# A change to a kernel

A Trainium2 kernel in raw Bass. Each change is traced through the code before it is run; then its result is given, and at the end why.

## The inputs

From the reference program:

~~~python
kernel_name = 'mk_hybrid_d1_jaxref_r8_807b40'
~~~

The reference program's inputs, by name, type and shape:

~~~text
L0_attn_a_x: float32 [2, 2048, 128]
L0_attn_a_w_qkv: float32 [128, 3072]
L0_attn_a_w_conv: float32 [16, 1, 13, 1]
L0_attn_a_w_fc: float32 [1024, 128]
L0_attn_a_b_fc: float32 [128]
L0_attn_b_W_attn: float32 [128, 384]
L0_attn_b_b_attn: float32 [384]
L0_attn_b_W_proj: float32 [128, 128]
L0_attn_b_b_proj: float32 [128]
L0_ffn_w_gate: float32 [352, 128]
L0_ffn_w_up: float32 [352, 128]
L0_ffn_w_down: float32 [128, 352]
~~~

## The kernel

This version passes the check below. Parts that the changes do not touch are left out, as marked.

~~~python
from contextlib import ExitStack
import concourse.bass as bass
from concourse import mybir
F32 = mybir.dt.float32
BF16 = mybir.dt.bfloat16
ALU = mybir.AluOpType
ACT = mybir.ActivationFunctionType
AX = mybir.AxisListType.X
P = 128
B, N = 2, 2048
NT = N // P
TILES = B * NT
H, DH, M = 16, 64, 32
# ... lines 14 to 21 left out
NG = -(-N // GRP)
NPAD = NG * GRP + 2 * HALO
HG = 4
U = HG * B
CH = H * DH // P
ITERS = 6
WN = NW * NG
LEAD = 2 * ITERS
F = 352
NWT = 6 * P + F
FK = (P, P, F - 2 * P)
BLK = 16
PN = TILES // 2
QN = TILES // 4
FILL = 4
HB, D = 16, 8
QD = 4
QW = QD * P
RG = 4
HR = HB // RG
VW = D + HR * D
# ... lines 43 to 48 stand in the diff
LIN_FILL = {27: -4, 28: -3, 29: -2, 30: -1}
TIE = 1.0 - 2.0 ** -23
SQ = (RND / 6.0) ** 0.5
def build(nc, x_d, wqkvT_d, band_d, wfc_d, bfc_d, wattn_d, battn_d, wproj_d, bproj_d,
          wg_d, wu_d, wd_d, eye_d, scaled_eye_d, tri_d, blockmask_d, headones_d, rowhead_d, valid_d, centre_d, out_d):
    with ExitStack() as ctx:
        def sb(name, shape, dt=F32):
            return ctx.enter_context(nc.sbuf_tensor(name, shape, dt))
        class Signals(dict):
            def __missing__(self, name):
                self[name] = ctx.enter_context(nc.semaphore(name))
                return self[name]
        s = Signals()
        def need(eng, name, value):
            if not (isinstance(value, int) and value <= 0):
                eng.wait_ge(s[name], value)
        X = sb("X", [P, TILES, P])
        eye_store = sb("eye", [P, P + 2])
        eye = eye_store[:, 0:P]
        stats = sb("stats", [P, TILES, 6])
        mv = sb("mv", [P, TILES, 2])
# ... lines 70 to 79 left out
        a_bd, aT_bd, wqkvT = (arena[:, k:k + n].rearrange("p (u c) -> p u c", c=P) for k, n in
                              ((NW * GRP, U * P), (NW * GRP + U * P, U * P), (B * NG * GRP, 3 * CH * P)))
# ... lines 82 to 87 left out
        sil = [xnt[:, 20 * P + k * F:20 * P + (k + 1) * F] for k in range(4)]
        wqkv, qbd1 = sb("wqkv", [P, 2 * H * DH]), sb("qbd1", [P, HR * QW])
        P3, P3T = qbd1[:, :], wqkv[:, :].rearrange("p (t c) -> p t c", c=P)
        qkM, kqM = (t[:, :].rearrange("p (h c) -> p h c", h=H) for t in (qbd1, wqkv))
# ... lines 92 to 96 left out
        G1_store = sb("G1", [P, B * HM])
        G1 = G1_store[:, :].rearrange("p (b n) -> p b n", b=B)
        hgrid = G1_store[:, 0:2 * F]
        early0, early1 = sb("early0", [P, 3 * CH * P]), sb("early1", [P, 3 * CH * P])
        wfc = early0[:, 2 * CH * P:].rearrange("p (c n) -> p c n", c=CH)
        Mh = early1[:, 0:H * P].rearrange("p (h n) -> p h n", h=H)
        G3 = early1[:, H * P:].rearrange("p (b n) -> p b n", b=B)
        blk_store = sb("blk", [P, 3 * NWT // BLK])
        a2s = sb("a2s", [P, 5, U])
        small = sb("small", [P, 4])
        row = sb("row", [1, 4])
        ones = sb("ones", [1, P])
        zT_store = sb("zT", [P, U * P])
        zT = zT_store[:, :].rearrange("p (u c) -> p u c", u=U)
        hquant = [t[:, 0:2 * F].rearrange("p (k n) -> p k n", k=2) for t in (band_store, zT_store)]
        kI = sb("kI", [P, 3, P])
        late = sb("late", [P, 3 * U * P])
        y3, y3T, W3 = (late[:, k * U * P:(k + 1) * U * P].rearrange("p (u c) -> p u c", u=U) for k in range(3))
# ... lines 115 to 118 left out
        a2 = late[:, 0:U * M].rearrange("p (u m) -> p u m", m=M)
        S1 = sb("S1", [P, NW * HM])
# ... lines 121 to 123 left out
        hmoved = [S1[:, k * 2 * F:(k + 1) * 2 * F] for k in range(2)]
        S1v, A1v = (t[0:WI, :].rearrange("p (w n) -> p w n", w=NW) for t in (S1, A1))
        r1 = sb("r1", [WI, 4, NW * H])
        wn, wq = S1[:, 0:NWT], A1[:, 0:NWT]
        kv, prod = late[:, 0:NWT], late[:, NWT:2 * NWT]
        wguT = sb("wguT", [P, 2 * F])
        wdT = sb("wdT", [P, 3, P])
        xoff = sb("xoff", [P, QD * P], BF16)
        hoff_store = sb("hoff", [P, 4 * F], BF16)
        hoff = [hoff_store[:, 2 * k * F:2 * (k + 1) * F] for k in range(2)]
# ... lines 134 to 136 left out
        hblk = [sb("hblk0", [P, 3, 2 * F // BLK]), sb("hblk1", [P, 3, 2 * F // BLK])]
# ... lines 138 to 158 left out
        ps = ctx.enter_context(nc.psum_tensor("ps", [P, 8, 512], F32))
        psf = ps[:, :, :].rearrange("p a b -> p (a b)")
        def banks(k, n, width):
            return psf[:, k * 512:(k + n) * 512].rearrange("p (u n) -> p u n", n=width)
        def quad_banks(q):
            return banks(2 * (q % 2), 2, 2 * P)
# ... lines 165 to 183 left out
        def up_banks(r, start=0, width=F):
# ... lines 185 to 191 left out
        def _(sp):
# ... lines 193 to 195 left out
            def load_qk(half):
                for k in range(2):
                    c = k * CH + half * CH // 2
                    sp.dma_start(wqkvT[:, c:c + CH // 2, :],
                                 wqkvT_d[c * P:(c + CH // 2) * P, :].rearrange("(c p) n -> p c n", p=P)).then_inc(s[f"qk_loaded{half}"], 16)
# ... lines 201 to 211 left out
            for j, w in enumerate((wg_d, wu_d)):
                sp.dma_start(wn[:, 3 * j * P:(3 * j + 2) * P].rearrange("p (c n) -> p c n", n=P),
                             w[0:2 * P, :].rearrange("(c p) n -> p c n", p=P)).then_inc(s["ffn_loaded"], 16)
                sp.dma_start(wn[0:FK[2], (3 * j + 2) * P:(3 * j + 3) * P], w[2 * P:F, :]).then_inc(s["ffn_loaded"], 16)
# ... lines 216 to 218 left out
            sp.dma_start(wqkvT[:, 2 * CH:, :], wqkvT_d[2 * CH * P:, :].rearrange("(c p) n -> p c n", p=P)).then_inc(s["a_loaded"], 16)
# ... lines 220 to 223 left out
            sp.wait_ge(s["av_done"], U)
# ... lines 225 to 238 left out
        def _(g):
# ... lines 240 to 242 left out
            def ffn(p):
# ... lines 244 to 252 left out
                def quantise_h(r):
# ... lines 254 to 259 left out
                    tt(out=blocks(hquant[k].rearrange("p k n -> p (k n)")), in0=blocks(hgrid),
                       in1=hblk[k][:, 2, :].unsqueeze(2).broadcast_to([P, 2 * F // BLK, BLK]), op=ALU.mult).then_inc(s["fh_quant"], 1)
# ... lines 262 to 274 left out
                g.memset(XNT[:, b, HALO + N:NPAD], 0.0)
            for k, c in enumerate((1e-5, -0.5, -1.0, RND * 4.0 / 3.0)):
                g.memset(lnc[:, k:k + 1], c)
            g.memset(ones[:, :], 1.0)
            g.memset(a_bd, 0.0)
            g.memset(one[:, :], 1.0).then_inc(s["filled"], 1)
            g.wait_ge(s["filled"], 1)
            def layernorm_moments(p, q):
                g.wait_ge(s["stats_done"], p * TILES + (q + 1) * QD)
                tiles = slice(q * QD, (q + 1) * QD)
                def const(k):
                    return lnc[:, k:k + 1].broadcast_to([P, QD])
                steps = ((0, mv[:, tiles, 1], const(0), ALU.add), (1, ln[:, 0, tiles], const(1), ALU.pow),
                         (2, mv[:, tiles, 0], const(2), ALU.mult), (3, ln[:, 2, tiles], ln[:, 1, tiles], ALU.mult))
                for k, (o, i0, i1, op) in enumerate(steps):
                    if k in (1, 3):
                        g.wait_ge(s["moment_step"], p * TILES + q * QD + k)
                    tt(out=ln[:, o, tiles], in0=i0, in1=i1, op=op).then_inc(s["moment_step"], 1)
            for q in range(TILES // QD):
                layernorm_moments(0, q)
            g.wait_ge(s["band_loaded"], 16 * 2)
# ... lines 296 to 301 stand in the diff
               op=ALU.mult).then_inc(s["w_quant"], 1)
            g.wait_ge(s["mh_done"], 2)
            g.memset(vbd[0], 0.0).then_inc(s["vbd_zeroed"], 1)
            def att1_scale(w):
                g.wait_ge(s["s1_scale"], w + 1)
                need(g, "conv_done", w - NW + 1)
                tt(out=A1v[:, w % NW, :].rearrange("p (h m) -> p h m", m=M), in0=S1v[:, w % NW, :].rearrange("p (h m) -> p h m", m=M),
                   in1=r1[:, 3, w % NW * H:(w % NW + 1) * H].unsqueeze(2).broadcast_to([WI, H, M]),
                   op=ALU.mult).then_inc(s["a1_done"], 1)
            def bfc_add(q):
                tt(out=X[:, q * QD:(q + 1) * QD, :], in0=X[:, q * QD:(q + 1) * QD, :],
                   in1=bfc[:, :].unsqueeze(1).broadcast_to([P, QD, P]), op=ALU.add).then_inc(s["bfc_added"], 1)
            g.wait_ge(s["wT_done"], 1)
            g.wait_ge(s["bfc_loaded"], 16)
            for w in range(B * WN):
                att1_scale(w)
                if w >= LEAD and w % NW == 0:
                    bfc_add((w - LEAD) // NW)
            g.wait_ge(s["w3_done"], 5)
            g.memset(vbd[1], 0.0).then_inc(s["vbd_zeroed"], 1)
            (step0, finish0), (step1, _) = ffn(0), ffn(1)
            def lin_bias(q):
                g.wait_ge(s["lin_xb_done"], q + 1)
                tt(out=X[:, q * QD:(q + 1) * QD, :], in0=X[:, q * QD:(q + 1) * QD, :],
                   in1=bproj[:, :].unsqueeze(1).broadcast_to([P, QD, P]), op=ALU.add).then_inc(s["lin_bias_added"], 1)
# ... lines 327 to 381 left out
        def _(a):
# ... lines 383 to 389 left out
                    last = act(XN[:, t, :], X[:, t, :], ACT.Identity, scale=rstd[:, t:t + 1], bias=shift[:, t:t + 1])
                last.then_inc(s["xn_act"], 1)
            def xnT_copy(q):
                b, t = divmod(q * QD, NT)
                a.wait_ge(s["xnT_done"], q + 1)
                act(xl[:, b, t // 2 * 4:t // 2 * 4 + 2 * QD].rearrange("p (t k) -> p t k", k=2), quad_banks(q)[:, :, P:P + 2],
                    ACT.Copy).then_inc(s["xl_copied"], 1)
                act(XNT[:, b, HALO + t * P:HALO + (t + QD) * P].rearrange("p (k c) -> p k c", c=P), quad_banks(q)[:, :, 0:P],
                    ACT.Copy).then_inc(s["xnT_copied"], 1)
            def product_copy(t, g):
                a.wait_ge(s["pairs_done"], g + 1)
                act(t[:, g % 4 * 4:g % 4 * 4 + 4, :], banks(pair_bank(g), 1, P), ACT.Copy).then_inc(s["pairs_copied_act"], 1)
            def g_copy(t, k, bank):
                a.wait_ge(s["g_done"], k + 1)
                act(t[:, :, k % 2 * HM // 2:(k % 2 + 1) * HM // 2].rearrange("p b (h m) -> p b h m", m=M),
                    ps[:, bank, :].rearrange("p (h b m) -> p b h m", b=B, m=M), ACT.Copy,
                    scale=DH ** -0.5 / SEG).then_inc(s["g_copied"], 1)
            for q in range(QN):
                normalise_tiles(q)
                if q > 0:
# ... lines 410 to 437 stand in the diff
                    a.wait_ge(s["norm_copied"], 1)
                act(y[:, 4 * hf:4 * hf + 4, :], banks(hf, 1, P), ACT.Copy, scale=0.25 if i else small[:, 2:3]).then_inc(s["y_copied"], 1)
            def att1_exp(w):
                a.wait_ge(s["s1_shifted"], w + 1)
                act(S1v[:, w % NW, :], S1v[:, w % NW, :], ACT.Exp).then_inc(s["s1_exp"], 1)
            def att1_copy(w):
# ... lines 444 to 455 stand in the diff
                    newton_y(i + 1, 0)
                att1_exp(2 * i + 1)
                if i + 1 < ITERS:
                    newton_y(i + 1, 1)
                if i > 0:
                    att1_copy(2 * i - 1)
            def att3_exp(n):
                b = n % B
                a.wait_ge(s["s3_max"], n + 1)
                act(P3, psf[:, 0:N], ACT.Exp, bias=m3[:, 0, b:b + 1],
                    accum_out=m3[:, 1, b:b + 1]).then_inc(s["s3_exp"], 1)
            def att3_copies(n):
                for k in (1, 3):
                    a.wait_ge(s["p3T_done"], 4 * n + k + 1)
                    act(P3T[:, 4 * k:4 * k + 4, :], banks(5, 1, P), ACT.Copy).then_inc(s["p3T_copied_act"], 1)
            def att3_value(n):
                a.wait_ge(s["av_done"], n + 1)
                a.wait_ge(s["s3_recip"], n + 1)
                act(y3[:, unit(n)[2], :], ps[:, 6, 0:P], ACT.Copy, scale=m3[:, 2, n % B:n % B + 1]).then_inc(s["y3_done"], 1)
            def w3_copy(b, k):
                a.wait_ge(s["w3_done"], 3 * b + k + 1)
                act(of_batch((y3T, Fv, W3)[k], b), banks(W3_BANKS[b][k], 1, P), ACT.Copy).then_inc(s["w3_copied"], 1)
            a.wait_ge(s["g_copied"], 4)
            for n in range(U):
# ... lines 480 to 488 left out
                if n == U - 1:
                    w3_copy(0, 0)
                att1_copy(w - 1)
                if n == U - 1:
# ... lines 493 to 497 left out
            att3_value(U - 1)
# ... lines 499 to 502 left out
            def ffn(p):
# ... lines 504 to 512 left out
                def xT_copy(q):
# ... lines 514 to 516 left out
                    act(xT[q % 2], ps[:, x_bank(q), :].rearrange("p (k c) -> p k c", k=QD), ACT.Copy).then_inc(s["fx_T_copied"], 1)
                def silu(t):
# ... lines 519 to 521 left out
                    act(sil[t % 4], ps[:, GATE_BANK, 0:F], ACT.Silu).then_inc(s["f_silu"], 1)
                def hT_copy(r):
                    n = ffn_pairs(p, r)
                    need(a, "f_down", n - 1)
                    for k in range(2):
                        a.wait_ge(s["fh_T"], 2 * n + k + 1)
                        act(hT[r % 2][:, k, :, :], ps[:, T_BANK + k, 0:3 * P].rearrange("p (c n) -> p c n", c=3),
                            ACT.Copy).then_inc(s["fh_T_copied"], 1)
                def down_copy(r):
                    n = ffn_pairs(p, r)
                    a.wait_ge(s["f_down"], n + 1)
                    act(X[:, 2 * r:2 * r + 2, :], ps[:, T_BANK + 1, 0:2 * P].rearrange("p (k c) -> p k c", k=2), ACT.Copy).then_inc(s["f_x_done"], 1)
# ... lines 534 to 576 left out
            def lin_xbT(q):
                a.wait_ge(s["lin_xT_done"], q + 1)
                need(a, "lin_v_done", q)
                act(xbT, ps[:, turn_bank(q), :], ACT.Copy).then_inc(s["lin_xbT_copied"], 1)
# ... lines 581 to 588 left out
            def lin_pk(q):
                a.wait_ge(s["lin_pkT_done"], q + 1)
                need(a, "lin_state_added", lin_states((q - 1) * QD))
                act(pk[q % 2], ps[:, FRONT_A, :].rearrange("p (k c) -> p k c", c=P), ACT.Copy).then_inc(s["lin_pk_copied"], 1)
            def lin_spread(q):
                a.wait_ge(s["lin_rden_done"], q + 1)
                need(a, "lin_rdenT_done", q)
                act(rdenB.rearrange("p (k h i) -> p k h i", k=QD, i=D), rden.unsqueeze(3).broadcast_to([P, QD, HB, D]),
                    ACT.Copy).then_inc(s["lin_rden_spread"], 1)
            def lin_raw(n):
                a.wait_ge(s["lin_s23_done"], n + 1)
                need(a, "lin_masked_pool", n)
                act(raw.rearrange("p (a n) -> p a n", a=2), ps[:, SCORE_BANK + 2:SCORE_BANK + 4, :], ACT.Copy).then_inc(s["lin_raw_copied"], 1)
            def lin_yT(n):
                a.wait_ge(s["lin_num_done"], n + 1)
                need(a, "lin_proj_done", n - 1)
                act(ynT[n % 2], ps[:, NUM_BANK, 0:P], ACT.Copy).then_inc(s["lin_yT_copied"], 1)
# ... lines 606 to 652 left out
        def _(v):
            tt, ts, stt = nc.vector.tensor_tensor, nc.vector.tensor_scalar, nc.vector.scalar_tensor_tensor
            reduce, copy, recip = nc.vector.tensor_reduce, nc.vector.tensor_copy, nc.vector.reciprocal
# ... lines 656 to 659 left out
            def normalise_tile(q):
                v.wait_ge(s["moment_step"], (q + 1) * QD)
                t = q * QD + 3
                ts(out=XN[:, t, :], in0=X[:, t, :], scalar1=rstd[:, t:t + 1], scalar2=shift[:, t:t + 1],
                   op0=ALU.mult, op1=ALU.add).then_inc(s["xn_dve"], 1)
            def product_copy(t, g):
                v.wait_ge(s["pairs_done"], g + 1)
                copy(out=t[:, g % 4 * 4:g % 4 * 4 + 4, :], in_=banks(pair_bank(g), 1, P)).then_inc(s["pairs_copied_dve"], 1)
# ... lines 668 to 671 left out
                if q > 0:
                    normalise_tile(q - 1)
            product_copy(kqM, 0)
            product_copy(kqM, 1)
            normalise_tile(QN - 1)
            product_copy(kqM, 2)
            product_copy(kqM, 3)
            v.wait_ge(s["ffn_loaded"], 16 * 5)
            def by_block(t):
                return t.rearrange("p (k j) -> p k j", j=BLK)
            reduce(out=blk[:, 0, :], in_=by_block(wn), axis=AX, op=ALU.max, apply_absolute_value=True).then_inc(s["w_chain"], 1)
            v.wait_ge(s["w_chain"], 1)
            ts(out=blk[:, 2, :], in0=blk[:, 0, :], scalar1=1.0 / 6.0, scalar2=1e-12, op0=ALU.mult,
               op1=ALU.max).then_inc(s["w_chain"], 1)
            v.wait_ge(s["w_chain"], 2)
            recip(out=blk[:, 1, :], in_=blk[:, 2, :]).then_inc(s["w_chain"], 1)
            v.wait_ge(s["w_chain"], 3)
            stt(out=by_block(kv), in0=by_block(wn), scalar=TIE, in1=blk[:, 1, :].unsqueeze(2).broadcast_to([P, NWT // BLK, BLK]),
                op0=ALU.mult, op1=ALU.mult).then_inc(s["w_chain"], 1)
            product_copy(qkM, 4)
            v.wait_ge(s["w_abs"], 1)
# ... lines 693 to 699 stand in the diff
            v.wait_ge(s["a2_chain"], 1)
            tt(out=a2[:, :, :], in0=scores2, in1=a2s[:, 0, :].unsqueeze(2).broadcast_to([P, U, M]),
               op=ALU.subtract).then_inc(s["a2_shifted"], 1)
            v.wait_ge(s["a2_exp"], 1)
            reduce(out=a2s[:, 1, :], in_=a2[:, :, :], axis=AX, op=ALU.add).then_inc(s["a2_chain"], 1)
            v.wait_ge(s["a2_chain"], 2)
            recip(out=a2s[:, 2, :], in_=a2s[:, 1, :]).then_inc(s["a2_chain"], 1)
            v.wait_ge(s["a2_chain"], 3)
            v.wait_ge(s["filled"], 1)
            for c in range(4):
                k = slice(32 * c, 32 * c + 32)
                last = tt(out=a_bd[k, :, 32 * c:32 * c + 32], in0=a2[k, :, :], in1=a2s[k, 2, :].unsqueeze(2).broadcast_to([32, U, M]),
                          op=ALU.mult)
            last.then_inc(s["abd_done"], 1)
# ... lines 714 to 723 stand in the diff
            reduce(out=row[:, 0:2], in_=ps[0:1, 2, 0:2 * P].rearrange("p (k n) -> p k n", n=P), axis=AX,
                   op=ALU.max).then_inc(s["a2_chain"], 1)
            v.wait_ge(s["a2_chain"], 6)
            tt(out=row[:, 2:3], in0=row[:, 0:1], in1=row[:, 1:2], op=ALU.mult).then_inc(s["a2_chain"], 1)
            v.wait_ge(s["a2_chain"], 7)
            recip(out=row[:, 3:4], in_=row[:, 2:3]).then_inc(s["norm_done"], 1)
            v.wait_ge(s["norm_spread"], 1)
            copy(out=small[:, 2:3], in_=ps[:, 2, 2 * P:2 * P + 1]).then_inc(s["norm_copied"], 1)
            v.wait_ge(s["norm_copied"], 1)
            ts(out=zT[:, :, :], in0=a_bd, scalar1=small[:, 2:3], scalar2=None, op0=ALU.mult).then_inc(s["z0_done"], 1)
            v.wait_ge(s["consts_loaded"], 16 * 4)
            def att1_heads(t):
                return t.rearrange("p (h m) -> p h m", m=M)
            def att1_row(k, w):
                return r1[:, k, w % NW * H:(w % NW + 1) * H]
            def att1_shift(w):
                scores = att1_heads(ps[0:WI, score_bank(w), :])
                v.wait_ge(s["s1_done"], w + 1)
                reduce(out=att1_row(0, w), in_=scores, axis=AX, op=ALU.max).then_inc(s["s1_max"], 1)
                v.wait_ge(s["s1_max"], w + 1)
                need(v, "a1_done", w - NW + 1)
                tt(out=att1_heads(S1v[:, w % NW, :]), in0=scores, in1=att1_row(0, w).unsqueeze(2).broadcast_to([WI, H, M]),
                   op=ALU.subtract).then_inc(s["s1_shifted"], 1)
            def att1_sum(w):
                v.wait_ge(s["s1_exp"], w + 1)
                reduce(out=att1_row(1, w), in_=att1_heads(S1v[:, w % NW, :]), axis=AX, op=ALU.add).then_inc(s["s1_sum"], 1)
                v.wait_ge(s["s1_sum"], w + 1)
                edge = w % WN in (0, WN - 1)
                recip(out=att1_row(2 if edge else 3, w), in_=att1_row(1, w)).then_inc(s["s1_recip" if edge else "s1_scale"], 1)
                if edge:
                    v.wait_ge(s["s1_recip"], w // WN * 2 + w % WN // (WN - 1) + 1)
                    ts(out=att1_row(3, w), in0=att1_row(2, w), scalar1=valid[:, w % WN:w % WN + 1], scalar2=None,
                       op0=ALU.mult).then_inc(s["s1_scale"], 1)
            def newton_first(i):
                for hf in range(2):
                    v.wait_ge(s["y_copied"], 2 * i + hf + 1)
                    tt(out=t1[:, 4 * hf:4 * hf + 4, :], in0=kI[:, 0, :].unsqueeze(1).broadcast_to([P, 4, P]),
                       in1=y[:, 4 * hf:4 * hf + 4, :], op=ALU.subtract).then_inc(s["poly0"], 1)
            def newton_poly(i, stage, done):
                for hf in range(2):
                    v.wait_ge(s[done], 2 * i + hf + 1)
                    tt(out=t1[:, 4 * hf:4 * hf + 4, :], in0=kI[:, stage, :].unsqueeze(1).broadcast_to([P, 4, P]),
                       in1=banks(4 + hf, 1, P), op=ALU.subtract).then_inc(s[f"poly{stage}"], 1)
            def newton_zT(i):
                for hf in range(2):
                    v.wait_ge(s["zT_done"], 2 * i + hf + 1)
# ... lines 770 to 779 stand in the diff
                att1_sum(2 * i + 1)
                newton_zT(i)
            def att3_max(n):
                v.wait_ge(s["s3_done"], n + 1)
                reduce(out=m3[:, 0, n % B:n % B + 1], in_=psf[:, 0:N], axis=AX, op=ALU.max, negate=True).then_inc(s["s3_max"], 1)
            def att3_copies(n):
                for k in (0, 2):
                    v.wait_ge(s["p3T_done"], 4 * n + k + 1)
                    ts(out=P3T[:, 4 * k:4 * k + 4, :], in0=banks(4, 1, P), scalar1=1.0, scalar2=None,
                       op0=ALU.mult).then_inc(s["p3T_copied_dve"], 1)
                v.wait_ge(s["s3_exp"], n + 1)
                need(v, "y3_done", n - 1)
                recip(out=m3[:, 2, n % B:n % B + 1], in_=m3[:, 1, n % B:n % B + 1]).then_inc(s["s3_recip"], 1)
            for n in range(U):
                w = LEAD + NW * n
                if n > 0:
                    att1_sum(w - 1)
                att3_max(n)
                att1_shift(w)
                att1_sum(w)
                att3_copies(n)
                att1_shift(w + 1)
                att1_sum(w + 1)
                att1_shift(w + 2)
            att1_sum(B * WN - 1)
            def att_out(n):
                v.wait_ge(s["att_out_done"], n + 1)
                tt(out=X[:, n, :], in0=ps[:, OUT_BANK + n % 2, 0:P], in1=X[:, n, :], op=ALU.add).then_inc(s["att_x_done"], 1)
            def ffn(p):
# ... lines 809 to 820 left out
                def largest_x(q):
                    r = 2 * q - FILL
                    return up_banks(r, F, QD * P // BLK)[:, 1, :] if r >= 0 else xblk[:, 0, :]
                def largest_h(r):
                    return up_banks(r, F, 2 * F // BLK)[:, 0, :]
                def x_blocks():
                    return ps[:, X_BANK:X_BANK + 1, :]
                def absmax_x(q):
                    n = ffn_quads(p, q)
                    v.wait_ge(s["fx_norm"], n + 1)
                    reduce(out=largest_x(q).unsqueeze(1), in_=blocks(x_blocks()), axis=AX, op=ALU.max,
# ... lines 832 to 838 left out
                def move_x(q):
# ... lines 840 to 842 left out
                    tt(out=xmoved, in0=ps[:, X_BANK, :], in1=xoff[:, :], op=ALU.add).then_inc(s["fx_moved"], 1)
                def gated(r):
                    v.wait_ge(s["f_silu"], ffn_tiles(p, 2 * r + 2))
                    v.wait_ge(s["f_up"], ffn_tiles(p, 2 * r + 2))
                    k = 20 * P + 2 * F * (r % 2)
                    tt(out=up_banks(r), in0=up_banks(r), in1=pair(xnt[:, k:k + 2 * F]), op=ALU.mult).then_inc(s["f_h"], 1)
                def absmax_h(r):
                    v.wait_ge(s["f_h"], ffn_pairs(p, r + 1))
                    reduce(out=pair(largest_h(r)), in_=blocks(up_banks(r)), axis=AX, op=ALU.max,
                           apply_absolute_value=True).then_inc(s["fh_absmax"], 1)
                def ratio_h(r):
                    n = ffn_pairs(p, r)
                    v.wait_ge(s["fh_inverse"], n + 1)
                    stt(out=blocks(up_banks(r)), in0=blocks(up_banks(r)), scalar=TIE,
                        in1=pair(hblk[r % 2][:, 1, :]).unsqueeze(3).broadcast_to([P, 2, F // BLK, BLK]), op0=ALU.mult,
                        op1=ALU.mult).then_inc(s["fh_ratio"], 1)
                def move_h(r):
# ... lines 860 to 862 left out
                    tt(out=pair(hmoved[r % 2]), in0=up_banks(r), in1=pair(hoff[r % 2][:, :]), op=ALU.add).then_inc(s["fh_moved"], 1)
# ... lines 864 to 894 left out
            def lin_phi(q):
                v.wait_ge(s["lin_eq_capped"], q + 1)
                need(v, "lin_qk_done", q - 1)
                stt(out=phq[q % 2], in0=ps[:, FRONT_B, :], scalar=bias_qk[:, 2:3], in1=eq, op0=ALU.add,
# ... lines 899 to 901 left out
                stt(out=phk[q % 2], in0=ps[:, FRONT_A, :], scalar=bias_qk[:, 3:4], in1=ek, op0=ALU.add,
                    op1=ALU.max).then_inc(s["lin_phk_done"], 1)
            def lin_scan(q):
# ... lines 905 to 909 left out
                nc.vector.tensor_tensor_scan(out=kcum[q % 2], data0=one[:, 0:1].broadcast_to([P, QW]), data1=phk[q % 2],
                                             initial=0.0 if fresh else kcum[1 - q % 2][:, QW - 1:QW], op0=ALU.mult,
                                             op1=ALU.add).then_inc(s["lin_kcum_done"], 1)
            def lin_v(q):
# ... lines 914 to 916 left out
                tt(out=vbd[q % 2].rearrange("p k (h w) -> p k h w", w=VW)[:, :, :, 0:D],
                   in0=ps[:, FRONT_B, :].rearrange("p (k h j) -> p k h j", k=QD, j=D),
                   in1=bias_v[:, :].rearrange("p (h j) -> p h j", j=D).unsqueeze(1).broadcast_to([P, QD, HB, D]),
                   op=ALU.add).then_inc(s["lin_v_copied"], 1)
            def lin_den(q):
                v.wait_ge(s["lin_den_done"], q + 1)
                ts(out=den, in0=ps[:, FRONT_B, 0:QD * HB].rearrange("p (k h) -> p k h", h=HB), scalar1=1e-6, scalar2=None,
                   op0=ALU.add).then_inc(s["lin_den_copied"], 1)
# ... lines 925 to 945 left out
            def lin_out(n):
                v.wait_ge(s["lin_proj_done"], n + 1)
                v.wait_ge(s["lin_bias_added"], n // QD + 1)
                tt(out=X[:, n, :], in0=ps[:, NUM_BANK, 0:P], in1=X[:, n, :], op=ALU.add).then_inc(s["lin_x_done"], 1)
# ... lines 950 to 962 left out
            for r in range(PN + 3):
# ... lines 964 to 967 left out
                if r == 14:
                    v.wait_ge(s["b_loaded"], 16 * 8)
                    v.wait_ge(s["vbd_zeroed"], 2)
                    ts(out=bias_qk[:, 2:4], in0=bias_qk[:, 0:2], scalar1=1.0, scalar2=None, op0=ALU.add).then_inc(s["lin_bias_qk"], 1)
# ... lines 972 to 1011 left out
        def _(pe):
            mm, tp = nc.tensor.matmul, nc.tensor.transpose
            pe.wait_ge(s["eye_loaded"], 16)
            def quad_transposes(q):
# ... lines 1016 to 1018 left out
                for k in range(QD):
                    if k == 3:
                        pe.wait_ge(s["xn_dve"], q + 1)
                    last = mm(quad_banks(q)[:, k, 0:P + 2], XN[:, q * QD + k, :], eye_store[:, :], start=True, stop=True)
                last.then_inc(s["xnT_done"], 1)
            def pair_products(k, half):
                need(pe, "pairs_copied_dve", 2 * half + 2 if k else 0)
                for c in range(4):
                    for r in range(2):
                        ch, rows = 4 * half + c, slice(DH * r, DH * r + DH)
                        last = mm(banks(pair_bank(2 * half + r), 1, P)[:, c, :], wqkvT[rows, (1 - k) * CH + ch, :],
                                  wqkvT[rows, k * CH + ch, :], start=True, stop=True)
                        if c == 3:
                            last.then_inc(s["pairs_done"], 1)
            def landmark_products(t, bank, half):
                for k in range(8):
                    last = mm(banks(bank, 1, B * M)[:, k, :], t[:, 8 * half + 4 * (k % 2) + k // 2, :],
                              xl[:, :, :].rearrange("p b m -> p (b m)"), start=True, stop=True)
                last.then_inc(s["g_done"], 1)
            for q in range(QN):
                quad_transposes(q)
                if q in (4, 6):
                    half = q // 2 - 2
                    pe.wait_ge(s[f"qk_loaded{half}"], 32)
                    pair_products(0, half)
            pair_products(1, 0)
            pe.wait_ge(s["xnT_copied"], QN - 1)
            pe.wait_ge(s["xl_copied"], QN)
            landmark_products(kqM, 0, 0)
            pe.wait_ge(s["pairs_copied_dve"], 4)
            landmark_products(kqM, 1, 1)
            pair_products(1, 1)
            pe.wait_ge(s["xnT_copied"], QN)
            pe.wait_ge(s["g_copied"], 2)
            for b in range(B):
                for c in range(4):
                    last = mm(banks(2, 1, M)[32 * c:32 * c + 32, 0:U, :].rearrange("p (g b) m -> p g b m", b=B)[:, :, b, :], xl[:, b, :],
                              G1[:, b, :].rearrange("p (g c m) -> p g c m", c=4, m=M)[:, :, c, :], start=True, stop=True)
            last.then_inc(s["sim2_done"], 1)
# ... lines 1058 to 1082 stand in the diff
                              start=True, stop=True)
                last.then_inc(s[name], 1)
            def att1_scores(w):
                b = w // WN
                need(pe, "s1_shifted", w)
                mm(ps[0:WI, score_bank(w), :], XNT[:, b, w % WN * WO:w % WN * WO + WI], G1[:, b, :], start=True,
                   stop=True).then_inc(s["s1_done"], 1)
            def att1_conv(w):
                pe.wait_ge(s["a1_done"], w + 1)
                need(pe, "conv_copied", w if w < LEAD - 2 else w - 1)
                for g in range(HG):
                    for c in range(4):
                        h = 4 * g + c
                        last = mm(ps[32 * c:32 * c + 32, conv_bank(w), g * WO:(g + 1) * WO], A1v[:, w % NW, h * M:(h + 1) * M],
# ... lines 1097 to 1108 stand in the diff
            def newton_zT(i):
                for hf in range(2):
                    pe.wait_ge(s["poly2"], 2 * i + hf + 1)
                    need(pe, "zT_copied", 2 * i - 1 + hf)
                    if i == 0:
# ... lines 1114 to 1138 stand in the diff
                att1_scores(2 * i + 1)
                if i + 1 < ITERS:
                    newton_y(i)
                newton_zT(i)
                if i > 0:
                    att1_conv(2 * i - 1)
            def att3_scores(n):
                b, g, _ = unit(n)
                for k in range(4):
                    last = mm(ps[:, k, :], G3[:, b, g * P:(g + 1) * P], XNT[:, b, HALO + 512 * k:HALO + 512 * (k + 1)],
                              start=True, stop=True)
                last.then_inc(s["s3_done"], 1)
            def att3_transposes(n):
                pe.wait_ge(s["s3_exp"], n + 1)
                for k in range(4):
                    need(pe, "p3T_copied_act" if k % 2 else "p3T_copied_dve", 2 * n + k // 2)
                    for t in range(4):
                        last = tp(banks(4 + k % 2, 1, P)[:, t, :], P3[:, (4 * k + t) * P:(4 * k + t + 1) * P], eye[:, :])
                    last.then_inc(s["p3T_done"], 1)
            def att3_values(n):
                b = unit(n)[0]
# ... lines 1160 to 1162 left out
                for t in range(NT):
                    last = mm(ps[:, 6, 0:P], P3T[:, t, :], XN[:, b * NT + t, :], start=(t == 0), stop=(t == NT - 1))
                last.then_inc(s["av_done"], 1)
            def w3_turn(b):
                pe.wait_ge(s["y3_done"], HG * (b + 1))
                need(pe, "w3_copied", 3 * b)
                for g in range(HG):
                    last = tp(banks(W3_BANKS[b][0], 1, P)[:, g, :], y3[:, B * g + b, :], eye[:, :])
                last.then_inc(s["w3_done"], 1)
            def w3_fold(b):
                pe.wait_ge(s["w3_copied"], 3 * b + 1)
                for g in range(HG):
                    for c in range(4):
                        h = 4 * g + c
                        last = mm(banks(W3_BANKS[b][1], 1, P)[32 * c:32 * c + 32, g, :], y3T[:, B * g + b, 32 * c:32 * c + 32],
                                  Mh[:, CH * (h % 2) + h // 2, :], start=True, stop=True)
                last.then_inc(s["w3_done"], 1)
            def w3_last(b):
                pe.wait_ge(s["w3_copied"], 3 * b + 2)
                for g in range(HG):
                    last = mm(banks(W3_BANKS[b][2], 1, P)[:, g, :], zT[:, B * g + b, :], Fv[:, B * g + b, :], start=True, stop=True)
# ... lines 1184 to 1187 left out
            for n in range(U):
# ... lines 1189 to 1191 left out
                att1_scores(w)
# ... lines 1193 to 1196 left out
                if n == U - 1:
                    w3_turn(0)
                att1_scores(w + 1)
# ... lines 1200 to 1202 left out
                if n == U - 1:
                    w3_fold(0)
                att1_conv(w)
                att1_scores(w + 2)
            w3_last(0)
            att3_values(U - 1)
# ... lines 1209 to 1212 left out
            def att_out(n):
                b, t = divmod(n, NT)
                need(pe, "att_x_done", n - 1)
                for g in range(HG):
                    last = mm(ps[:, OUT_BANK + n % 2, 0:P], AT[:, g, b * NG * GRP + t * P:b * NG * GRP + (t + 1) * P], W3[:, B * g + b, :],
                              start=(g == 0), stop=(g == HG - 1))
                last.then_inc(s["att_out_done"], 1)
            def ffn(p):
                def x_transposes(q, r):
# ... lines 1222 to 1224 left out
                    for k in range(QD):
                        last = tp(ps[:, x_bank(q), k * P:(k + 1) * P], xquant[:, k, :], eye[:, :])
                    last.then_inc(s["fx_T"], 1)
                def gate(t):
# ... lines 1229 to 1231 left out
                    mm(ps[:, GATE_BANK, 0:F], xT[t // QD % 2][:, t % QD, :], wguT[:, 0:F], start=True, stop=True).then_inc(s["f_gate"], 1)
                def up(t):
                    r = t // 2
                    need(pe, "fh_moved", ffn_pairs(p, max(r - 1, 0)))
                    mm(up_banks(r)[:, t % 2, :], xT[t // QD % 2][:, t % QD, :], wguT[:, F:2 * F], start=True, stop=True).then_inc(s["f_up"], 1)
                def h_transposes(r):
# ... lines 1238 to 1241 left out
                    for k in range(2):
                        if k == 1:
                            need(pe, "f_x_done", n)
                        for c in range(3):
                            last = tp(ps[0:FK[c], T_BANK + k, c * P:(c + 1) * P], hquant[r % 2][:, k, c * P:c * P + FK[c]], eye[:, :])
                        last.then_inc(s["fh_T"], 1)
                def down_mms(r):
                    n = ffn_pairs(p, r)
                    pe.wait_ge(s["fh_T_copied"], 2 * n + 2)
                    for k in range(2):
                        for c in range(3):
                            last = mm(ps[:, T_BANK + 1, k * P:(k + 1) * P], hT[r % 2][0:FK[c], k, c, :], wdT[0:FK[c], c, :],
                                      start=(c == 0), stop=False)
                        last = mm(ps[:, T_BANK + 1, k * P:(k + 1) * P], eye[:, :], X[:, 2 * r + k, :], start=False, stop=True)
# ... lines 1256 to 1273 left out
            def lin_transposes(q):
                pe.wait_ge(s["lin_xb_done"], q + 1)
                need(pe, "lin_den_copied" if q == 1 else "lin_qn_done", q)
                for k in range(QD):
                    last = tp(ps[:, turn_bank(q), k * P:(k + 1) * P], xb[:, k, :], eye[:, :])
                last.then_inc(s["lin_xT_done"], 1)
            def lin_q_mm(q):
                pe.wait_ge(s["lin_xbT_copied"], q + 1)
                need(pe, "lin_den_copied", q)
                mm(ps[:, FRONT_B, :], wattn[:, 0:P], xbT, start=True, stop=True).then_inc(s["lin_q_done"], 1)
            def lin_k_mm(q):
                need(pe, "lin_qn_done", q)
                mm(ps[:, FRONT_A, :], wattn[:, P:2 * P], xbT, start=True, stop=True).then_inc(s["lin_k_done"], 1)
            def lin_v_mms(q):
                pe.wait_ge(s["lin_phq_done"], q + 1)
                for k in range(QD):
                    last = mm(ps[:, FRONT_B, k * P:(k + 1) * P], xbT[:, k * P:(k + 1) * P], wattn[:, 2 * P:3 * P], start=True, stop=True)
                last.then_inc(s["lin_v_done"], 1)
                pe.wait_ge(s["lin_phk_done"], q + 1)
                for k in range(QD):
                    last = tp(ps[:, FRONT_A, k * P:(k + 1) * P], phk[q % 2][:, k * P:(k + 1) * P], eye[:, :])
                last.then_inc(s["lin_pkT_done"], 1)
            def lin_den_mms(q):
                pe.wait_ge(s["lin_qk_done"], q + 1)
                pe.wait_ge(s["lin_v_copied"], q + 1)
                for k in range(QD):
                    last = mm(ps[:, FRONT_B, k * HB:(k + 1) * HB], qk[:, k * P:(k + 1) * P], headones[:, :], start=True, stop=True)
                last.then_inc(s["lin_den_done"], 1)
            def lin_rdenT(q):
                pe.wait_ge(s["lin_rden_spread"], q + 1)
                pe.wait_ge(s["lin_pk_copied"], q + 1)
                for k in range(QD):
                    last = tp(ps[:, FRONT_A, k * P:(k + 1) * P], rdenB[:, k * P:(k + 1) * P], eye[:, :])
                last.then_inc(s["lin_rdenT_done"], 1)
            def lin_scores(n):
# ... lines 1309 to 1311 left out
                for r in range(RG):
                    if r == 2:
                        need(pe, "lin_raw_copied", n)
                    last = mm(ps[:, SCORE_BANK + r, :].rearrange("p (h t) -> p h t", t=P), phk[q % 2][32 * r:32 * r + 32, k * P:(k + 1) * P],
# ... lines 1316 to 1319 left out
            def lin_attend(n):
# ... lines 1321 to 1323 left out
                if not fresh:
                    pe.wait_ge(s["lin_state_copied"], lin_states(n))
                    mm(ps[:, NUM_BANK, 0:P], state[n % 2], qn[q % 2][:, k * P:(k + 1) * P], start=True, stop=False,
# ... lines 1327 to 1329 left out
                for j in range(HR):
                    for r in range(RG):
                        w = r * HR * VW + 32 * j
                        last = mm(ps[32 * r:32 * r + 32, NUM_BANK, 0:P], vbd[q % 2][:, k, w:w + 32], masked[n % 2][:, r * HR + j, :],
                                  start=fresh and j == 0, stop=j == HR - 1, skip_group_check=True)
                last.then_inc(s["lin_num_done"], 1)
            def lin_state_mm(n):
# ... lines 1337 to 1339 left out
                mm(ps[:, STATE_BANK, 0:P], pk[q % 2][:, k, :], vbd[q % 2][:, k, :].rearrange("p (h w) -> p h w", w=VW)[:, :, 0:D],
                   start=n % NT == 0, stop=True, skip_group_check=True).then_inc(s["lin_state_added"], 1)
            def lin_proj(n):
                pe.wait_ge(s["lin_yT_copied"], n + 1)
                mm(ps[:, NUM_BANK, 0:P], ynT[n % 2], wproj[:, :], start=True, stop=True).then_inc(s["lin_proj_done"], 1)
# ... lines 1345 to 1409 left out
def kernel(**inputs):
# ... lines 1411 to 1420 left out
    eye = np.eye(P, dtype=np.float32)
    token = np.arange(NG * NW)[None, :] * WO - HALO + np.arange(WI)[:, None]
    blockmask = np.kron(np.eye(HB), np.ones((D, D)))
    headones = np.kron(np.eye(HB), np.ones((D, 1)))
    rowhead = np.tile(np.kron(np.eye(HR), np.ones((D, 1))), (RG, 1))
    arrays = {
        "x": w["L0_attn_a_x"], "wqkvT": np.ascontiguousarray(qkv.T), "band": band,
# ... lines 1428 to 1430 left out
        "eye": np.concatenate([eye, np.kron(np.eye(2, dtype=np.float32), np.ones((SEG, 1), np.float32))], axis=1),
        "scaled_eye": np.stack([7 * eye, 15 * eye, 13 * eye], axis=1),
        "tri": np.triu(np.ones((P, P), np.float32)), "blockmask": blockmask.astype(np.float32),
        "headones": headones.astype(np.float32), "rowhead": rowhead.astype(np.float32),
        "centre": np.eye(WI, WO, -HALO, dtype=np.float32),
# ... lines 1436 to 1444 left out
~~~

## The check

Each version is built for the chip and then run in the instruction-level simulator with its race detector on. The run must end, and the outputs must be finite and agree with the reference within bounds. A version can fail by a data race, a semaphore race, a deadlock, NaN or inf, wrong values, a read of memory that it has not written, or a refusal by the build. The simulator fills memory that was never written with NaN and refuses most reads of bytes that still belong to an earlier tile.

## Change 1, to the kernel above

~~~diff
--- before.py
+++ after.py
@@ -43,6 +43,7 @@
 RND = 4194304.0
 RND_MIN = RND * (1.0 + 2.0 ** -7)
 GATE_BANK, X_BANK, T_BANK, OUT_BANK = 0, 7, 5, 5
+MH_BANKS = (6, 2)
 W3_BANKS = ((0, 1, 2), (3, 0, 1))
 FRONT_A, FRONT_B, SCORE_BANK, STATE_BANK, NUM_BANK = 7, 0, 1, 5, 6
 ATT_FILL = {13: -4, 19: -3, 25: -2, 31: -1}
@@ -296,6 +297,7 @@
             tt(out=band[:, :, :], in0=band[:, :, :], in1=centre[:, :].unsqueeze(1).broadcast_to([WI, H, WO]),
                op=ALU.add).then_inc(s["band_done"], 1)
             g.wait_ge(s["w_chain"], 6)
+            g.wait_ge(s["abd_done"], 1)
             tt(out=wn, in0=prod, in1=offset[:, :], op=ALU.subtract).then_inc(s["w_grid"], 1)
             g.wait_ge(s["w_grid"], 1)
             tt(out=blocks(wq), in0=blocks(wn), in1=blk[:, 2, :].unsqueeze(2).broadcast_to([P, NWT // BLK, BLK]),
@@ -410,28 +412,28 @@
                     xnT_copy(q - 1)
             xnT_copy(QN - 1)
             product_copy(qkM, 5)
+            g_copy(G1, 0, 0)
             a.wait_ge(s["w_chain"], 4)
             act(offset[:, 0:NWT], kv[:, 0:NWT], ACT.Abs, scale=RND).then_inc(s["w_abs"], 1)
-            g_copy(G1, 0, 0)
             g_copy(G1, 1, 1)
             product_copy(qkM, 7)
+            product_copy(qkM, 6)
             a.wait_ge(s["a2_shifted"], 1)
             act(a2[:, :, :], a2[:, :, :], ACT.Exp, scale=1.0 / SEG).then_inc(s["a2_exp"], 1)
             g_copy(G3, 2, 3)
             g_copy(G3, 3, 4)
             a.wait_ge(s["aT_done"], 1)
             act(aT_bd[:, 0:4, :], banks(0, 1, P), ACT.Copy).then_inc(s["aT_copied"], 1)
-            a.wait_ge(s["aT_summed"], 1)
+            a.wait_ge(s["aT_summed"], 2)
             act(aT_bd[:, 4:8, :], banks(1, 1, P), ACT.Copy).then_inc(s["aT_copied"], 1)
             def weights_copy():
                 a.wait_ge(s["wT_done"], 1)
-                act(wguT[:, :].rearrange("p (g n) -> p g n", g=2), ps[:, 5:7, 0:F], ACT.Copy)
-                act(wdT[:, 0:2, :], ps[:, 7, 0:2 * P].rearrange("p (c n) -> p c n", n=P), ACT.Copy)
-                act(wdT[0:FK[2], 2, :], ps[0:FK[2], 7, 2 * P:3 * P], ACT.Copy).then_inc(s["wT_copied"], 1)
-            weights_copy()
+                act(wguT[:, :].rearrange("p (g n) -> p g n", g=2), ps[:, 0:2, 0:F], ACT.Copy)
+                act(wdT[:, 0:2, :], ps[:, 3, 0:2 * P].rearrange("p (c n) -> p c n", n=P), ACT.Copy)
+                act(wdT[0:FK[2], 2, :], ps[0:FK[2], 3, 2 * P:3 * P], ACT.Copy).then_inc(s["wT_copied"], 1)
             def mh_copy(k):
-                a.wait_ge(s["mh_done"], k + 1)
-                act(Mh[:, CH * k:CH * (k + 1), :], banks(3 * k + 3, 2, P), ACT.Copy).then_inc(s["mh_copied"], 1)
+                a.wait_ge(s["mh_done"], 2)
+                act(Mh[:, CH * k:CH * (k + 1), :], banks(MH_BANKS[k], 2, P), ACT.Copy).then_inc(s["mh_copied"], 1)
             def newton_y(i, hf):
                 a.wait_ge(s["Y_done"], 2 * i + hf + 1)
                 if i == 0:
@@ -444,12 +446,15 @@
                 a.wait_ge(s["conv_done"], w + 1)
                 act(AT[:, :, w * WO:(w + 1) * WO], ps[:, conv_bank(w), 0:HG * WO].rearrange("p (g n) -> p g n", g=HG),
                     ACT.Copy).then_inc(s["conv_copied"], 1)
+            a.wait_ge(s["w_grid"], 1)
             for hf in range(2):
                 newton_y(0, hf)
+            mh_copy(1)
             mh_copy(0)
-            mh_copy(1)
             for i in range(ITERS):
                 att1_exp(2 * i)
+                if i == 0:
+                    weights_copy()
                 if i > 0:
                     att1_copy(2 * i - 2)
                 if i + 1 < ITERS:
@@ -693,7 +698,6 @@
             ts(out=offset[:, :], in0=offset[:, :], scalar1=RND_MIN, scalar2=None, op0=ALU.max).then_inc(s["w_chain"], 1)
             v.wait_ge(s["w_chain"], 5)
             tt(out=prod, in0=kv, in1=offset[:, :], op=ALU.add).then_inc(s["w_chain"], 1)
-            product_copy(qkM, 6)
             scores2 = banks(2, 1, M)[:, 0:U, :]
             v.wait_ge(s["sim2_done"], 1)
             reduce(out=a2s[:, 0, :], in_=scores2, axis=AX, op=ALU.max).then_inc(s["a2_chain"], 1)
@@ -714,10 +718,10 @@
             tt(out=a2s[:, 3, :], in0=a2s[:, 1, :], in1=a2s[:, 2, :], op=ALU.mult).then_inc(s["a2_chain"], 1)
             v.wait_ge(s["a2_chain"], 4)
             reduce(out=small[:, 0:1], in_=a2s[:, 3, :], axis=AX, op=ALU.max).then_inc(s["a2_chain"], 1)
-            v.wait_ge(s["aT_done"], 1)
-            reduce(out=a2s[:, 4, 4:8], in_=banks(1, 1, P), axis=AX, op=ALU.add).then_inc(s["aT_summed"], 1)
             v.wait_ge(s["aT_copied"], 1)
             reduce(out=a2s[:, 4, 0:4], in_=banks(0, 1, P), axis=AX, op=ALU.add).then_inc(s["aT_summed"], 1)
+            v.wait_ge(s["aT_done"], 2)
+            reduce(out=a2s[:, 4, 4:8], in_=banks(1, 1, P), axis=AX, op=ALU.add).then_inc(s["aT_summed"], 1)
             v.wait_ge(s["aT_summed"], 2)
             reduce(out=small[:, 1:2], in_=a2s[:, 4, :], axis=AX, op=ALU.max).then_inc(s["sums_done"], 1)
             v.wait_ge(s["sums_rows_done"], 1)
@@ -770,10 +774,14 @@
                     ts(out=zT[:, 4 * hf:4 * hf + 4, :], in0=banks(6 + hf, 1, P), scalar1=0.25, scalar2=None,
                        op0=ALU.mult).then_inc(s["zT_copied"], 1)
             v.wait_ge(s["band_done"], 1)
+            v.wait_ge(s["w_quant"], 1)
             for i in range(ITERS):
                 newton_first(i)
-                att1_shift(2 * i)
+                if i > 0:
+                    att1_shift(2 * i)
                 newton_poly(i, 1, "U_done")
+                if i == 0:
+                    att1_shift(2 * i)
                 att1_sum(2 * i)
                 newton_poly(i, 2, "V_done")
                 att1_shift(2 * i + 1)
@@ -1058,25 +1066,29 @@
             pe.wait_ge(s["pairs_copied_dve"], 5)
             pe.wait_ge(s["pairs_copied_act"], 1)
             landmark_products(qkM, 3, 0)
-            pe.wait_ge(s["pairs_copied_dve"], 6)
-            pe.wait_ge(s["pairs_copied_act"], 2)
+            pe.wait_ge(s["pairs_copied_act"], 3)
             landmark_products(qkM, 4, 1)
             pe.wait_ge(s["abd_done"], 1)
-            for u in range(U):
-                last = tp(banks(0, 2, P)[:, u, :], a_bd[:, u, :], eye[:, :])
-            last.then_inc(s["aT_done"], 1)
-            pe.wait_ge(s["w_quant"], 1)
-            for g in range(2):
+            for hf in range(2):
+                for u in range(4):
+                    last = tp(banks(hf, 1, P)[:, u, :], a_bd[:, 4 * hf + u, :], eye[:, :])
+                last.then_inc(s["aT_done"], 1)
+            def sum_rows():
+                pe.wait_ge(s["sums_done"], 1)
+                for k in range(2):
+                    last = mm(ps[0:1, 2, k * P:(k + 1) * P], small[:, k:k + 1], eye[:, :], start=True, stop=True)
+                last.then_inc(s["sums_rows_done"], 1)
+            def weight_turns():
+                pe.wait_ge(s["w_quant"], 1)
+                pe.wait_ge(s["y_copied"], 2)
+                pe.wait_ge(s["mh_copied"], 1)
+                for g in range(2):
+                    for c in range(3):
+                        tp(ps[:, g, c * P:c * P + FK[c]], wq[0:FK[c], (3 * g + c) * P:(3 * g + c + 1) * P],
+                           eye[0:FK[c], 0:FK[c]])
                 for c in range(3):
-                    tp(ps[:, 5 + g, c * P:c * P + FK[c]], wq[0:FK[c], (3 * g + c) * P:(3 * g + c + 1) * P],
-                       eye[0:FK[c], 0:FK[c]])
-            for c in range(3):
-                last = tp(ps[0:FK[c], 7, c * P:(c + 1) * P], wq[:, 6 * P + c * P:6 * P + c * P + FK[c]], eye[:, :])
-            last.then_inc(s["wT_done"], 1)
-            pe.wait_ge(s["sums_done"], 1)
-            for k in range(2):
-                last = mm(ps[0:1, 2, k * P:(k + 1) * P], small[:, k:k + 1], eye[:, :], start=True, stop=True)
-            last.then_inc(s["sums_rows_done"], 1)
+                    last = tp(ps[0:FK[c], 3, c * P:(c + 1) * P], wq[:, 6 * P + c * P:6 * P + c * P + FK[c]], eye[:, :])
+                last.then_inc(s["wT_done"], 1)
             def product(bank, lhsT, rhs, hf, name):
                 for u in range(4):
                     last = mm(banks(bank + hf, 1, P)[:, u, :], lhsT[:, 4 * hf + u, :], rhs[:, 4 * hf + u, :],
@@ -1097,12 +1109,12 @@
                                   band[:, h, :], start=True, stop=True)
                 last.then_inc(s["conv_done"], 1)
             def newton_mid(i, stage, name):
-                if i == 0 and stage == 0:
-                    pe.wait_ge(s["mh_copied"], 1)
                 for hf in range(2):
                     pe.wait_ge(s[f"poly{stage}"], 2 * i + hf + 1)
                     product(4, y, t1, hf, name)
             def newton_y(i):
+                if i == 0:
+                    pe.wait_ge(s["wT_copied"], 1)
                 for hf in range(2):
                     pe.wait_ge(s["poly2"], 2 * i + hf + 1)
                     product(0, y, t1, hf, "Y_done")
@@ -1114,25 +1126,34 @@
                         pe.wait_ge(s["z0_done"], 1)
                         pe.wait_ge(s["mh_copied"], 2)
                     product(6, t1, zT, hf, "zT_done")
-            pe.wait_ge(s["aT_copied"], 2)
             for hf in range(2):
+                pe.wait_ge(s["aT_copied"], hf + 1)
+                if hf == 0:
+                    pe.wait_ge(s["aT_summed"], 1)
                 product(0, aT_bd, aT_bd, hf, "Y_done")
+                if hf == 0:
+                    sum_rows()
             pe.wait_ge(s["norm_done"], 1)
             mm(ps[:, 2, 2 * P:2 * P + 1], ones[:, :], row[:, 3:4], start=True, stop=True).then_inc(s["norm_spread"], 1)
             pe.wait_ge(s["a_loaded"], 16 * 2)
             pe.wait_ge(s["g_copied"], 4)
-            pe.wait_ge(s["wT_copied"], 1)
+            pe.wait_ge(s["norm_copied"], 1)
             for c in range(CH):
                 for k in range(2):
-                    last = mm(banks(3 * k + 3, 2, P)[:, c, :], wqkvT[DH * k:DH * (k + 1), 2 * CH + c, :],
+                    last = mm(banks(MH_BANKS[k], 2, P)[:, c, :], wqkvT[DH * k:DH * (k + 1), 2 * CH + c, :],
                               wfc[DH * k:DH * (k + 1), c, :], start=True, stop=True)
                     if c == CH - 1:
                         last.then_inc(s["mh_done"], 1)
             pe.wait_ge(s["band_done"], 1)
             pe.wait_ge(s["norm_copied"], 1)
             for i in range(ITERS):
-                att1_scores(2 * i)
+                if i > 0:
+                    att1_scores(2 * i)
                 newton_mid(i, 0, "U_done")
+                if i == 0:
+                    pe.wait_ge(s["mh_copied"], 1)
+                    att1_scores(0)
+                    weight_turns()
                 if i > 0:
                     att1_conv(2 * i - 2)
                 newton_mid(i, 1, "V_done")
~~~

### Trace

1. Hunks in order.
- `MH_BANKS = (6, 2)`: banks 6,7 for k=0 and 2,3 for k=1 (before: 3,4 and 6,7).
- Pool: `abd_done` wait before `w_grid`.
- ACT: `g_copy(G1, 0, 0)` earlier; `product_copy(qkM, 6)` added; second aT copy waits `aT_summed` 2; `weights_copy` reads banks 0,1,3 and moves after `att1_exp(0)`; `mh_copy` waits 2 and runs 1 then 0; `w_grid` wait before `newton_y(0, ·)`.
- DVE: copy 6 removed; bank 0 summed before bank 1; `w_quant` wait; `att1_shift(0)` after the first poly.
- PE: `pairs_copied_act` 3; `aT_done` counts to 2; `sum_rows` between two products; weight turns inside i=0; new `wT_copied`, `mh_copied` and `norm_copied` waits.

2. Pair copies. Calls (0,0), (0,1), (1,0), (1,1) raise `pairs_done` to 2, 4, 6, 8. ACT copies g=5, 7, 6 with waits 6, 8, 7, so `pairs_copied_act` is 1, 2, 3. DVE copies 0 to 4, giving 5. `landmark_products(qkM, 3, 0)` indexes t[0..7], which are groups 4 and 5: DVE 5 and ACT 1. Half 1 indexes 8..15, groups 6 and 7: ACT 3. Does any printed wait still need DVE 6? `pair_products(1, 1)` needs 4, and the landmark wait for 6 is gone. Counts close.

3. Does `g_copy(G1, 0, 0)` before the `w_chain` 4 wait form a cycle? It needs `g_done` 1, hence `pairs_copied_dve` 2 and ACT's earlier xnT and xl copies. DVE makes copies 0 to 3 before the chain. DVE then waits `w_abs`, after copy 4; ACT reaches `w_abs` after g_copy 0. `sim2` needs `g_copied` 2, next on ACT. ACT's copy 7 needs `pair_products(1, 1)`, gated by DVE 4 and the kqM landmarks only. No cycle.

4. The aT transposes. PE writes bank 0 (`aT_done` 1), then bank 1 (2). ACT reads bank 0, `aT_copied` 1; DVE waits for that, sums bank 0, `aT_summed` 1. DVE waits `aT_done` 2, sums bank 1, `aT_summed` 2; ACT waits for 2 and copies bank 1. No two engines meet in one bank. Product hf=0 overwrites bank 0 after `aT_copied` 1 and `aT_summed` 1; hf=1 overwrites bank 1 after `aT_copied` 2, which followed both sums. Each of these semaphores has one incrementing engine.

5. `sum_rows` waits `sums_done`, which needs `aT_summed` 2 and so `aT_done` 2, already issued by PE. Its bank 2 held scores2, last read by DVE before `a2_shifted`, which precedes `sums_done` on DVE. The second product proceeds in bank 1 while DVE reads bank 2. `norm_done`, `norm_spread`, `norm_copied` follow with no wait on later PE work.

6. Mh products. Banks 2,3: bank 2 is last read by `copy(out=small[:, 2:3]...)`, closed by the new `norm_copied` wait; bank 3 by g_copy 2, closed by `g_copied` 4. Banks 6,7 are not landmark banks; pair copies into SBUF were all awaited in step 2. ACT waits `mh_done` 2, copies k=1 first, so `mh_copied` 1 means banks 2,3 are empty and 2 means 6,7 are empty. The destination slices of `Mh` remain `CH * k`, so the layout is unchanged.

7. `newton_mid(0, 0)` writes banks 4,5. The removed wait protected bank 4 from the old Mh use; Mh no longer touches it. Bank 4's G3 copy is under `g_copied` 4. Closed.

8. `score_bank` and `conv_bank` are left out. What do the printed waits fix? Before the change `att1_scores(0)` ran with Mh unread in 3,4,6,7 and Y possibly unread in 0,1, and the poly stages use 4,5: score bank 0 is therefore 2. Convs need a bank outside 0,1,4..7 as well, and `att1_conv(2i-2)` runs while scores 2i may be unread, so it is 3. `att1_scores(2i+1)` then has no wait on that conv's copy, so odd scores cannot be in 3; the full `s1_shifted >= w` wait matches one bank, 2. For the new order, `att1_scores(0)` comes after `mh_copied` 1, which frees bank 2.

9. Weight turns write banks 0,1 and 3. Banks 0,1: `y_copied` 2 says ACT read both Y halves. Bank 3: `mh_copied` 1. `wq` is complete by `w_quant`. ACT reads `ps[:, 0:2, 0:F]` and bank 3 after `wT_done`, the same shapes as before. Overwriters: `newton_y(0)` waits `wT_copied` 1; `att1_conv(0)` in bank 3 comes in trip i=1, after that wait. `att1_scores(1)` precedes the wait but is in bank 2 by step 8.

10. zT product at i=0 writes 6,7 under `mh_copied` 2 and `z0_done`. Closed.

11. SBUF aliases. `S1` holds `wn`, read by the w_quant instruction; `att1_shift(0)` writes S1 after the new DVE `w_quant` wait. `A1` holds `wq`; Pool's `att1_scale(0)` follows `wT_done`. `prod` is late[1120:2240]; a2 is late[0:256], over `kv`, and DVE writes it after reading `kv`, with ACT's read closed by `w_abs`. The declarations of y, t1 and `offset` are left out; if y or Mh shares bytes with prod or offset, ACT's `w_grid` wait orders them, and t1 is behind `w_quant`. The early zT write could only matter for bytes of `offset`, but zT has 1024 columns against 1120, and zT has its own store. AT copies over the arena start at trip 1, after `mh_done` 2.

12. Deadlock walk at i=0. Pool: `band_done`, `w_chain` 6, `abd_done`, `w_grid`, `w_quant`; none needs later PE work. ACT: y(0,0), y(0,1), mh 1, mh 0, exp(0). PE: U after `poly0`, then scores(0), turns, V. DVE: first, poly1 (U_done), shift(0) (`s1_done` 1), sum(0) (`s1_exp` 1), poly2 (V_done), shift(1). ACT exp(0) precedes `weights_copy`, so sum(0) is not held by `wT_done`. PE issues scores(1), then waits `wT_copied`, whose ACT instruction needs only `wT_done`. ACT y(1,0) gets `Y_done` 3 after that. Pool waits `mh_done`, then `wT_done`, both reached. Trip 1 and trip 5 keep the old order; at trip 5 no `newton_y` is issued on either side.

13. Weighing. All replaced waits have counterparts and no cycle appears. The riskiest access is the transposes into bank 3 beside Mh and the convs; `pe.wait_ge(s["mh_copied"], 1)` with the reversed copy order closes the first side and `pe.wait_ge(s["wT_copied"], 1)` the second. What remains is hidden aliasing or a left-out wait on a changed count. The forecast is a pass.

Verdict before the run: it passes the check (chance of passing: 86 in 100).

### Result

The version passed the check. It also gave the right result on a Trainium2 chip.

## Why change 1 passed

A near version failed with a data race:

~~~text
RaceCondition: Single-core race (core 0)
WRITE(S1) without proper synchronization with prior op READ(S1) which is Pool instruction #52, but this WRITE is only synchronized with Pool instructions through #51.
Prior Instruction I-183 :  PL TensorTensor wait:S[w_grid]>=1 out=[dt.float32@A1_set:[[1536, 128], [1, 1120]]] in=[dt.float32@S1_set:[[1536, 128], [1, 1120]], dt.float32@blk_set+140:[[210, 128], [1, 70], [0, 16]]] op=AluOpType.mult  update:S[w_quant]++1
[cut]
~~~

From that version to this one:

~~~diff
--- before.py
+++ after.py
@@ -775,4 +775,5 @@
                        op0=ALU.mult).then_inc(s["zT_copied"], 1)
             v.wait_ge(s["band_done"], 1)
+            v.wait_ge(s["w_quant"], 1)
             for i in range(ITERS):
                 newton_first(i)
~~~

The easiest break is `S1`. `wn` is `S1[:, 0:NWT]`, and Pool's quantising multiply reads it and raises `w_quant`; `att1_shift(0)` on DVE writes `S1v`, the same bytes. In the kernel before the change PE passed `pe.wait_ge(s["w_quant"], 1)` before it issued `att1_scores(0)`, so DVE's `s1_done` wait also covered Pool's read. The change puts `att1_scores(0)` ahead of `weight_turns()`, which now holds that wait, and that cover is gone. ACT's new `w_grid` wait before `newton_y(0, hf)` reaches DVE through `y_copied`, but covers only the Pool instruction that writes `wn`.

The message fits: the prior read is Pool #52, with `update:S[w_quant]++1`, and the write is synchronised only through #51, likely the `w_grid` instruction. The writer is not named; it is likely the subtract of `att1_shift(0)`. The one line added after the near version, `v.wait_ge(s["w_quant"], 1)`, stands before DVE's loop and orders the write after the read. The deciding rule comes from the code and the message: a wait covers another engine's instructions only up to the increment it rests on. The skill's big-picture page likewise says that engines synchronise only through semaphores.

The trace in hindsight. The forecast was right. Step 11 decided it: `att1_shift(0)` writes `S1` "after the new DVE `w_quant` wait", exactly the line the near version lacked. Its sizes recount: 1120 for `NWT`, late[1120:2240] for `prod`, 256 columns for `a2`. Step 8 rested on the left-out `score_bank` and `conv_bank`, inferred from waits, and step 9 on step 8; step 6 did not see `pair_bank`, and step 11 left open where `y`, `t1` and `offset` lie. The simulator pass settles these doubts for the checker, and the chip run gave the right result. Step 13 named bank 3 as the riskiest access, while the near version failed on `S1`.

To carry over. When a matmul is moved ahead of a block that begins with a wait, check which later writes on other engines relied on that wait through the matmul's semaphore, above all where two names share one SBUF store.
